# A change to a kernel

A Trainium2 kernel in raw Bass. Each change is traced through the code before it is run; then its result is given, and at the end why.

## The inputs

The reference program's inputs, by name, type and shape:

~~~text
L0_attn_x: float32 [16, 512, 256]
L0_attn_Wr: float32 [256, 256]
L0_attn_Wk: float32 [256, 256]
L0_attn_Wv: float32 [256, 256]
L0_attn_Wo: float32 [256, 256]
L0_attn_W1: float32 [1024, 256]
L0_attn_b1: float32 [1024]
L0_attn_W2: float32 [256, 1024]
L0_attn_b2: float32 [256]
L0_attn_ln1_g: float32 [256]
L0_attn_ln1_b: float32 [256]
L0_attn_ln2_g: float32 [256]
L0_attn_ln2_b: float32 [256]
L0_ffn_We: float32 [8, 256, 256]
L0_ffn_be: float32 [8, 256]
L0_ffn_Wg: float32 [256, 8]
L0_ffn_bg: float32 [8]
~~~

## The kernel

This version passes the check below. Parts that the changes do not touch are left out, as marked.

~~~python
import itertools
from contextlib import ExitStack
import concourse.bass as bass
from concourse import mybir
F32 = mybir.dt.float32
F32R = mybir.dt.float32r
U32 = mybir.dt.uint32
ALU = mybir.AluOpType
ACT = mybir.ActivationFunctionType
P = 128
B, T, D, F, E = 16, 512, 256, 1024, 8
STEPS = 16
N = STEPS * B
CHUNKS = T // STEPS
TILES = N // P
# ... lines 16 to 18 left out
EPS = 1e-5
# ... lines 20 to 30 left out
LAG_S = 3
LAG_Z = 5
LAG_M = 6
LAG_F = 7
LIF_BEATS = CHUNKS + 4
FIRST_STEADY = LAG_F
LAST_FULL = CHUNKS - 1 + LAG_Y
LAST_BEAT = CHUNKS - 1 + LAG_F
FIRST_TAIL = CHUNKS + LAG_S
# ... lines 40 to 59 left out
STACK = ROW_HL + E
# ... lines 61 to 82 left out
class Beat:
    def __init__(self, k):
        self.k = k
    @property
    def edge(self):
        return self.k < FIRST_STEADY or self.k > LAST_FULL
    @property
    def split_y(self):
        return self.k >= FIRST_STEADY and self.has(LAG_RKV)
    @property
    def late(self):
        return self.k > LAST_FULL
    @property
    def ahead(self):
        return self.late and Beat(self.k - 1).late and self.has(LAG_S)
    @property
    def tail(self):
        return self.k >= FIRST_TAIL
    @property
    def last_m(self):
        return self.k == LAST_BEAT - LAG_F + LAG_M
    @property
    def early(self):
        return self.k < FIRST_STEADY
    @property
    def dve_spikes(self):
        return FK if self.edge else 0
    def value(self, per, lag, add=0):
        return per * (self.k - lag) + add
    def has(self, lag):
        return 0 <= self.k - lag < CHUNKS + (lag == LAG_X)
    def lif(self):
        return 0 <= self.k < LIF_BEATS
    def chunk(self, lag):
        return self.value(1, lag)
    def slot(self, lag, slots):
        return (self.k - lag) % slots
    def fills(self, add=0):
        done = lambda lag: min(max(self.k - lag, 0), CHUNKS)
        return 3 * done(LAG_RKV) + 4 * done(LAG_Y) + done(LAG_S) + add
    def w2_fills(self):
        return self.fills(-4 if Beat(self.k - 1).has(LAG_Y) else 0)
    def loads(self, lag, slots):
        return 16 * ((self.k - lag) // slots + 1)
def some(n):
    return n > 0
def build(nc, x_T, x_tok, w_rkv, w_o, w_1, w_2, w_e0, w_e, consts, out):
    with ExitStack() as ctx:
        def sb(name, shape, dt=F32):
            return ctx.enter_context(nc.sbuf_tensor(name, shape, dt))
        def sem(name):
            return ctx.enter_context(nc.semaphore(name))
# ... lines 135 to 147 left out
        neg_half = sb("neg_half", [P, TILES])
# ... lines 149 to 157 left out
        x1n = sb("x1n", [P, TILES, D])
# ... lines 159 to 180 left out
        stats = [sb(f"stats{i}", [P, TILES, 6]) for i in range(4)]
        mv = [sb(f"mv{i}", [P, TILES, 2]) for i in range(4)]
        veps = [sb(f"veps{i}", [P, TILES]) for i in range(4)]
        shift = [sb(f"shift{i}", [P, TILES]) for i in range(4)]
        rstd = [sb(f"rstd{i}", [P, TILES]) for i in range(4)]
        ps_proj = ctx.enter_context(nc.psum_tensor("ps_proj", [P, 2, 2, N], F32))
        ps_attn = ctx.enter_context(nc.psum_tensor("ps_attn", [P, 2, 256], F32))
        ps_zx = ctx.enter_context(nc.psum_tensor("ps_zx", [P, 2, 256], F32))
        ps_e0 = ctx.enter_context(nc.psum_tensor("ps_e0", [P, TILES, 512], F32))
        ps_e = ctx.enter_context(nc.psum_tensor("ps_e", [P, 2, TILES, D], F32))
        consts_loaded = sem("consts_loaded")
        wrkv_loaded = [sem(f"wrkv_loaded{f}") for f in range(3)]
        wrkv_hi_ready, wrkv_lo_ready = sem("wrkv_hi_ready"), sem("wrkv_lo_ready")
        x_hi_ready, x_lo_ready = sem("x_hi_ready"), sem("x_lo_ready")
        xt_lowered = sem("xt_lowered")
        bias_hi_ready, bias_lo_ready = sem("bias_hi_ready"), sem("bias_lo_ready")
        wo_loaded, wo_hi_ready, wo_lo_ready = sem("wo_loaded"), sem("wo_hi_ready"), sem("wo_lo_ready")
        y_hi_ready, y_lo_ready = sem("y_hi_ready"), sem("y_lo_ready")
        raw_loaded = [sem(f"raw_loaded{i}") for i in range(RAW_SLOTS)]
        split_hi, w1_low_ready, low_written = sem("split_hi"), sem("w1_low_ready"), sem("low_written")
        raw_lowered = [sem(f"raw_lowered{i}") for i in range(RAW_SLOTS)]
        xt_loaded = [sem("xt_loaded0"), sem("xt_loaded1")]
        xa_loaded, xb_loaded = sem("xa_loaded"), sem("xb_loaded")
        out_stored, tail_stored = sem("out_stored"), sem("tail_stored")
        vec_set, pool_set = sem("vec_set"), sem("pool_set")
        proj_filled, proj_read = sem("proj_filled"), sem("proj_read")
        lif = sem("lif")
        state_steps = sem("state_steps")
        y_steps, attn_done, ln1_steps = sem("y_steps"), sem("attn_done"), sem("ln1_steps")
        x1n_ready, x1T_done, x1_ready = sem("x1n_ready"), sem("x1T_done"), sem("x1_ready")
        x1_hi_ready, x1_lo_ready = sem("x1_hi_ready"), sem("x1_lo_ready")
        s1_ready = sem("s1_ready")
        z_ready, zT_done, xb_ready = sem("z_ready"), sem("zT_done"), sem("xb_ready")
        ln2_steps, ln3_steps = sem("ln2_steps"), sem("ln3_steps")
        x3T_done, x3_hi_ready, x3_lo_ready = sem("x3T_done"), sem("x3_hi_ready"), sem("x3_lo_ready")
        rstd_ready = [sem(f"rstd_ready{i}") for i in range(4)]
        e0_done, expert_done = sem("e0_done"), sem("expert_done")
        gate_steps, gexp_ready = sem("gate_steps"), sem("gexp_ready")
# ... lines 219 to 224 stand in the diff
        ADDED = 16 * (E // 2 - 1)
        GATES_DONE = 13
        def experts_of(fill):
            if fill == E - 2:
                return (E - 1,), range(TILES)
            first = 1 + 2 * (fill // TILES)
            return (first, first + 1), (fill % TILES,)
        def term_fills(e):
            return min(2 * ((e + 1) // 2), E - 1)
        def pieces_of(p):
            if p < W1_PIECES:
                s = slice(p * PIECE, (p + 1) * PIECE)
# ... lines 237 to 252 left out
        def bias_bank(k):
            return ps_attn if Beat(k).late else ps_zx
        def expert_bank(b, fill):
            if not b.tail:
                return ps_e[:, (b.slot(LAG_M, 2) * (E - 1) + fill) % 2]
            i = ((E - 1) * (b.k - FIRST_TAIL) + fill) % 4
            first = (FIRST_TAIL - LAG_M) * (E - 1) % 2
            return ps_e[:, (first + i) % 2] if i < 2 else ps_proj[:, i - 2]
        def res_of(b):
            return x1n if b.k == LAST_BEAT else xa if b.k == FIRST_TAIL else res
        def run_beats(beat):
            for k in range(LAG_X, LAST_BEAT + 1):
                beat(Beat(k))
        block = ctx.enter_context(nc.Block())
        @block.sync
        def _(sp):
            def load_xt(b):
# ... lines 270 to 272 left out
                sp.dma_start(xt[:, s], x_T[b.chunk(LAG_X)]).then_inc(xt_loaded[s], 16)
            def beat(b):
# ... lines 275 to 286 left out
                if b.k == LAG_X:
                    load_xt(Beat(LAG_X + 1))
                    sp.dma_start(cst[:], consts).then_inc(consts_loaded, 16)
                    sp.dma_start(wo[:], w_o).then_inc(wo_loaded, 16)
                if b.has(LAG_Y - 1):
                    if some(b.value(LN1_STEPS, LAG_Y, 1)):
                        sp.wait_ge(ln1_steps, b.value(LN1_STEPS, LAG_Y, 1))
                    sp.dma_start(xa[:], x_tok[b.chunk(LAG_Y - 1)]).then_inc(xa_loaded, 16)
# ... lines 295 to 301 left out
        def _(pe):
            def split_product(dst, parts):
                mm, n = None, 3 * len(parts)
                i = 0
                for a_hi, a_lo, b_hi, b_lo in parts:
                    for lhs, rhs in ((a_hi, b_hi), (a_lo, b_hi), (a_hi, b_lo)):
                        mm = pe.matmul(dst, lhs, rhs, start=(i == 0), stop=(i == n - 1))
                        i += 1
                return mm
# ... lines 311 to 314 left out
            def rkv(b, f):
# ... lines 316 to 319 left out
                bank = proj_bank(b, f)
                for e in range(2):
# ... lines 322 to 324 left out
                    mm = split_product(ps_proj[:, bank, e, :],
                                       [(wrkv_hi[:, f, cols(k)], wrkv_lo[:, f, cols(k)], x_hi[:, k, :], x_lo[:, k, :])
                                        for k in range(DK)])
                mm.then_inc(proj_filled, 1)
            def attn(b):
# ... lines 330 to 334 left out
                if not b.split_y:
                    for j in range(TILES):
                        for k in range(DK):
                            mm = pe.matmul(ps_attn[:, j, :], y[:, k * N + j * P:k * N + (j + 1) * P],
                                           wo[:, k, :], start=(k == 0), stop=(k == DK - 1))
                else:
# ... lines 341 to 343 left out
                    for j in range(TILES):
                        def tile(k):
                            return slice(k * N + j * P, k * N + (j + 1) * P)
                        mm = split_product(ps_attn[:, j, :], [(y_hi[:, tile(k)], y_lo[:, tile(k)], wo_hi[:, k, :], wo_lo[:, k, :])
                                                              for k in range(DK)])
                mm.then_inc(attn_done, 1)
            def transpose4(dst, src_tile, done):
                for i in range(2):
                    for j in range(2):
                        mm = pe.transpose(dst[:, i, j * P:(j + 1) * P], src_tile(i, j), ident)
                mm.then_inc(done, 1)
            def x1_T(b):
                pe.wait_ge(x1n_ready, b.value(1, LAG_Y, 1))
                transpose4(ps_attn, lambda k, j: x1n[:, j, k * P:(k + 1) * P], x1T_done)
# ... lines 358 to 360 left out
            def w2(b, fill):
                bank = proj_bank(b, fill)
                pe.wait_ge(s1_ready, b.value(FK, LAG_S, FK))
                for e in range(DK):
                    for ft in range(FK):
                        for part, wp in enumerate((w2_hi, w2_lo)):
                            c = ft * D + e * P
                            mm = pe.matmul(ps_proj[:, bank, e, :], wp[:, c:c + P], s1[:, ft, :],
                                           start=(ft == 0 and part == 0), stop=(ft == FK - 1 and part == 1))
                mm.then_inc(proj_filled, 1)
            def w1(b, fill0, groups):
                for f in groups:
                    bank = proj_bank(b, fill0 + f)
# ... lines 374 to 376 left out
                    for e in range(2):
                        for k in range(DK):
                            if f == 0 and e == 0:
                                pe.wait_ge(x1_hi_ready, b.value(DK, LAG_Y, k + 1))
                            for wp in (w1_hi, w1_lo):
                                pe.matmul(ps_proj[:, bank, e, :], wp[:, cols(k, e)], x1_hi[:, k, :],
# ... lines 383 to 385 left out
                        for k in range(DK):
                            if f == 0 and e == 0:
                                pe.wait_ge(x1_lo_ready, b.value(DK, LAG_Y, k + 1))
                            mm = pe.matmul(ps_proj[:, bank, e, :], w1_hi[:, cols(k, e)], x1_lo[:, k, :],
                                           start=False, stop=(k == DK - 1))
                    mm.then_inc(proj_filled, 1)
# ... lines 392 to 394 left out
            def expert0(b):
# ... lines 396 to 398 left out
                for j in range(TILES):
                    mm = split_product(ps_e0[:, j, 0:D + E],
                                       [(*x3_tile(b, LAG_M, k, j), we0_hi[:, k * (D + E):(k + 1) * (D + E)],
                                         we0_lo[:, k * (D + E):(k + 1) * (D + E)]) for k in range(DK)])
                mm.then_inc(e0_done, 1)
            def expert(b, fill):
                if b.tail and (b.k > FIRST_TAIL or fill > 1):
                    if b.k == FIRST_TAIL and fill < 4:
                        pe.wait_ge(proj_read, b.fills())
                    elif b.last_m and fill == E - 2:
                        pe.wait_ge(last_added, fill - 4 - 1)
                    else:
                        pe.wait_ge(term_ready, b.value(E - 1, LAG_M, fill - 3))
                elif some(b.value(E - 1, LAG_M, fill - 1)):
                    pe.wait_ge(term_ready, b.value(E - 1, LAG_M, fill - 1))
                bank = expert_bank(b, fill)
                experts, tiles = experts_of(fill)
                rows = slice(experts[0] - 1, experts[-1])
                for j in tiles:
# ... lines 418 to 424 stand in the diff
                    pe.wait_ge(fin_steps, b.value(FIN_STEPS, LAG_F, 1))
                for j in range(TILES):
                    mm = pe.transpose(ps_attn[0:STACK, j, 0:P], gate_parts[:, j, :].bitcast(F32), ident)
                mm.then_inc(gateT_done, 1)
            def biases(b):
                pe.wait_ge(gateT_ready, b.value(1, LAG_M, 1))
                if b.has(LAG_Z) and not b.late:
                    pe.wait_ge(x3_lo_ready, b.value(1, LAG_Z, 1))
                if b.k == LAG_M:
                    pe.wait_ge(bias_lo_ready, 1)
                for j in range(TILES):
                    mm = pe.matmul(bias_bank(b.k)[:, j, :], gate_T[:, j, :], bias_stack[:], start=True, stop=True)
                mm.then_inc(bias_done, 1)
            def z_T(b):
                pe.wait_ge(z_ready, b.value(2, LAG_Z, 2))
                if Beat(b.k - 1).late:
                    pe.wait_ge(x3_lo_ready, b.value(1, LAG_Z))
                elif b.has(LAG_F):
                    pe.wait_ge(fin_steps, b.value(FIN_STEPS, LAG_F, 1))
# ... lines 444 to 451 left out
            def tail(b):
                for part in (0, 1, 2, 3):
                    expert(b, part)
                if b.last_m:
# ... lines 456 to 467 left out
                after = Beat(b.k + 1)
# ... lines 469 to 471 left out
            def beat(b):
# ... lines 473 to 482 left out
                if b.has(LAG_M) and b.k > LAG_M and not Beat(b.k - 1).late:
# ... lines 484 to 533 left out
                if b.k == LAG_M - 1:
                    pe.wait_ge(low_written, PIECES - W1_PIECES)
                    expert0(Beat(LAG_M))
                    for part in (0, 1):
                        expert(Beat(LAG_M), part)
# ... lines 539 to 543 left out
                if b.has(LAG_M):
# ... lines 545 to 549 left out
                    after = Beat(b.k + 1)
# ... lines 551 to 559 left out
        def _(act):
            def copy(out_, in_):
                return nc.scalar.activation(out_, in_, ACT.Identity)
            def negative(out_, in_):
                return nc.scalar.activation(out_, in_, ACT.Identity, scale=-1.0)
            def to_lif(b, fill, col, tiles, bias, scale=1.0):
                bank = b.fills(fill) % 2
                dst = U[:, (b.k + 1) % 2, :, :]
                act.wait_ge(proj_filled, b.fills(fill + 1))
                if bias is None:
                    v = dst[:, :, col:col + tiles * B].rearrange("p t (g b) -> p g t b", b=B)
                    copy(v, ps_proj[:, bank, 0:tiles, :].rearrange("p g (t b) -> p g t b", b=B)).then_inc(proj_read, 1)
                    return
                for e in range(tiles):
                    last = nc.scalar.activation(dst[:, :, col + e * B:col + (e + 1) * B],
                                                ps_proj[:, bank, e, :].rearrange("p (t b) -> p t b", b=B),
                                                ACT.Identity, bias=cst[:, bias + e:bias + e + 1], scale=scale)
                last.then_inc(proj_read, 1)
            def read_x1(b):
# ... lines 579 to 586 left out
                for dst, done in ((x1_hi[:], x1_hi_ready), (x1[:, slot], x1_ready)):
                    for k in range(DK):
                        nc.scalar.activation(dst[:, k, :], ps_attn[:, k, :], ACT.Identity,
                                             bias=cst[:, C_BE1 + k:C_BE1 + k + 1],
                                             scale=cst[:, C_G1 + k:C_G1 + k + 1]).then_inc(done, 1)
            def read_expert(b, fill):
                act.wait_ge(expert_done, b.value(E - 1, LAG_M, fill + 1))
                experts, tiles = experts_of(fill)
                bank = expert_bank(b, fill)
                for e in experts:
                    if e == 1:
                        if some(b.value(FIN_STEPS, LAG_M + 1)):
                            act.wait_ge(fin_steps, b.value(FIN_STEPS, LAG_M + 1))
# ... lines 600 to 603 left out
                for e in experts:
                    for j in tiles:
                        dst = odd_sum[:, b.slot(LAG_M, 2), j, :] if e == 1 else term[:, e - 2, j * D:(j + 1) * D]
                        src = bank[:, e - experts[0] if len(experts) == 2 else j, :]
                        last = nc.scalar.activation(dst, src, ACT.Identity,
                                                    scale=gate[:, b.slot(LAG_M, 2), j, e:e + 1])
# ... lines 610 to 618 left out
            def normalised(ln, dst, src):
                for j in range(TILES):
                    last = nc.scalar.activation(dst[:, j, :], src[:, j, :], ACT.Identity,
                                                bias=shift[ln][:, j:j + 1], scale=rstd[ln][:, j:j + 1])
                return last
            def read_x3(b):
                act.wait_ge(x3T_done, b.value(1, LAG_Z, 1))
                if some(b.value(E - 1, LAG_Z + 2, E - 1)):
                    act.wait_ge(expert_done, b.value(E - 1, LAG_Z + 2, E - 1))
# ... lines 628 to 640 left out
            def norm_x1(b):
                act.wait_ge(ln1_steps, b.value(LN1_STEPS, LAG_Y, LN1_STEPS))
                normalised(0, x1n, x1n).then_inc(x1n_ready, 1)
            def norm_x3(b):
                act.wait_ge(ln3_steps, b.value(LN3_STEPS, LAG_Z, LN3_STEPS))
                if b.has(LAG_M):
                    act.wait_ge(e0_added, b.value(2, LAG_M, 2))
                if some(b.value(1, LAG_Z)):
                    act.wait_ge(x3T_done, b.value(1, LAG_Z))
                normalised(2, x3, w).then_inc(x3_ready, 1)
            def weigh(b):
                act.wait_ge(gate_steps, b.value(GATE_STEPS, LAG_M, 7))
                nc.scalar.activation(gexp[:], gdiff[:], ACT.Exp).then_inc(gexp_ready, 1)
            def turned_gates(b):
                act.wait_ge(gateT_done, b.value(1, LAG_M, 1))
                if some(b.value(1, LAG_M)):
# ... lines 657 to 662 stand in the diff
                act.dma_start(out[b.chunk(LAG_F)], res_of(b)[:]).then_inc(tail_stored if b.tail else out_stored, 16)
            def tail(b):
                if b.has(LAG_M):
                    weigh(b)
                    for part in (0, 1):
                        read_expert(b, part)
                if b.has(LAG_Z):
                    for part in (2, 3):
                        read_expert(b, part)
                    norm_x3(b)
                if b.has(LAG_M):
                    turned_gates(b)
                if b.has(LAG_Z):
                    read_expert(b, 4)
                    read_x3(b)
                    if b.k == FIRST_TAIL + 1:
                        leave(Beat(FIRST_TAIL))
                    for part in (5, 6):
                        read_expert(b, part)
                if b.k > FIRST_TAIL:
                    leave(b)
            def beat(b):
# ... lines 685 to 771 left out
                        act.wait_ge(wrkv_loaded[f], 16)
                        negative(wrkv_hi[:, f, :], wrkv_raw[:, f, :]).then_inc(wrkv_hi_ready, 1)
                if not b.has(LAG_Y):
                    for p in pieces_in(b.k)[:1 if b.k == LAG_X else E]:
                        weight_high(p)
                if b.has(LAG_X) and b.k > LAG_X + 1:
                    low_x(b)
                if b.has(LAG_M):
                    for part in (4, 5, 6):
                        read_expert(b, part)
                        if part == 4 and b.has(LAG_Z) and b.late:
                            read_x3(b)
                if b.has(LAG_F):
# ... lines 785 to 791 stand in the diff
            def spikes_view(slot, tile, tiles):
                return U[:, slot, :, tile * B:(tile + tiles) * B]
            def lif_part(b, c0, c1):
                s = b.k % 2
                done = lif
                before = b.value(2 * STEPS, 0)
                def membrane(t):
                    if some(before + 2 * t):
                        dve.wait_ge(done, before + 2 * t)
                    v.scalar_tensor_tensor(out=U[:, s, t, c0:c1], in0=V[:, c0:c1], scalar=0.5,
                                           in1=U[:, s, t, c0:c1], op0=ALU.mult, op1=ALU.add).then_inc(done, 1)
                def reset(t):
                    dve.wait_ge(done, before + 2 * t + 1)
                    u = U[:, s, t, c0:c1]
                    v.scalar_tensor_tensor(out=V[:, c0:c1], in0=u, scalar=THRESHOLD, in1=u,
                                           op0=ALU.is_lt, op1=ALU.mult).then_inc(done, 1)
# ... lines 808 to 810 left out
            def z_sum(b, k):
# ... lines 812 to 816 left out
                v.scalar_tensor_tensor(out=z[:, k, :].rearrange("p (t b) -> p t b", b=B), in0=s2,
                                       scalar=THRESHOLD,
                                       in1=x1[:, b.slot(LAG_Z, 4), k, :].rearrange("p (t b) -> p t b", b=B),
                                       op0=ALU.is_ge, op1=ALU.add).then_inc(z_ready, 1)
            def state_step(b, n):
# ... lines 822 to 830 left out
                elif part == 1:
                    op = v.scalar_tensor_tensor(out=kv[:, steps, :], in0=U[:, b.k % 2, steps, DK * B:2 * DK * B],
                                                scalar=THRESHOLD, in1=kv[:, steps, :],
                                                op0=ALU.is_ge, op1=ALU.mult)
                else:
# ... lines 836 to 838 left out
                    op = v.scalar_tensor_tensor(out=h[:, t, :], in0=h[:, (t - 1) % STEPS, :], scalar=DECAY,
                                                in1=kv[:, t, :], op0=ALU.mult, op1=ALU.add)
                op.then_inc(state_steps, 1)
            def state_in_lif(b, slot):
                if not 0 <= b.k < CHUNKS:
# ... lines 844 to 849 left out
            def y_stage(b, step):
                if step < STATE_TAIL:
                    state_step(Beat(b.k - LAG_Y), STATE_STEPS - STATE_TAIL + step)
# ... lines 853 to 856 left out
                for k in range(DK):
                    v.scalar_tensor_tensor(out=y[:, k * N:(k + 1) * N].rearrange("p (t b) -> p t b", b=B),
                                           in0=spikes_view((b.k - 1) % 2, k, 1), scalar=THRESHOLD,
                                           in1=h[:, :, k * B:(k + 1) * B],
                                           op0=ALU.is_ge, op1=ALU.mult).then_inc(y_steps, 1)
            def bn_stats(ln, j, src, steps):
                v.bn_stats(stats[ln][:, j, :], src).then_inc(steps, 1)
            def bn_aggr(b, ln, steps, per, lag, done):
                after(steps, per, lag, b, done)
                for j in range(TILES):
                    v.bn_aggr(mv[ln][:, j, :], stats[ln][:, j, :]).then_inc(steps, 1)
            def mean_shift(b, ln, steps, lag):
                dve.wait_ge(rstd_ready[ln], b.value(2, lag, 2))
                v.scalar_tensor_tensor(out=shift[ln][:], in0=mv[ln][:, :, 0], scalar=-1.0, in1=rstd[ln][:],
                                       op0=ALU.mult, op1=ALU.mult).then_inc(steps, 1)
            def ln1_sum(b):
# ... lines 873 to 876 left out
                v.tensor_tensor(x1n[:], xa[:], ps_attn[:], ALU.add).then_inc(ln1_steps, 1)
            def ln2_scale(b, j):
                if j == 0 and some(b.value(1, LAG_Z)):
                    dve.wait_ge(x3_ready, b.value(1, LAG_Z))
                v.scalar_tensor_tensor(out=w[:, j, :], in0=ps_zx[:, j, :], scalar=mv[1][:, j, 0:1],
                                       in1=ln2_gain, op0=ALU.subtract, op1=ALU.mult).then_inc(ln2_steps, 1)
            def ln2_add(b, j):
                v.scalar_tensor_tensor(out=w[:, j, :], in0=w[:, j, :], scalar=rstd[1][:, j:j + 1],
                                       in1=xb[:, j, :], op0=ALU.mult, op1=ALU.add).then_inc(ln2_steps, 1)
# ... lines 886 to 892 left out
            def x3_low(b):
                dve.wait_ge(x3_hi_ready, b.value(1, LAG_Z, 1))
                s = b.slot(LAG_Z, 2)
                if some(b.value(E - 1, LAG_Z + 2, E - 1)):
                    dve.wait_ge(expert_done, b.value(E - 1, LAG_Z + 2, E - 1))
                v.tensor_tensor(x3_lo[:, s], ps_zx[:], x3_hi[:, s].bitcast(F32),
                                ALU.subtract).then_inc(x3_lo_ready, 1)
            def gate_stage(b, step):
                gslot = b.slot(LAG_M, 2)
                chain = lambda n: after(gate_steps, GATE_STEPS, LAG_M, b, n)
# ... lines 903 to 906 left out
                if step == 1:
                    chain(1)
                    for j in range(TILES):
                        v.max(top[:, j, :], logit[:, j, :]).then_inc(gate_steps, 1)
                if step == 2:
                    chain(3)
                    for j in range(TILES):
                        v.max_index(top_at[:, j, :], top[:, j, :], logit[:, j, :]).then_inc(gate_steps, 1)
                if step == 3:
                    chain(5)
# ... lines 917 to 920 left out
                if step == 4:
                    chain(6)
# ... lines 923 to 926 left out
                if step == 5:
                    dve.wait_ge(gexp_ready, b.value(1, LAG_M, 1))
                    v.tensor_scalar(gden[:], gexp[:], -1.0, -1.0, ALU.mult, ALU.add).then_inc(gate_steps, 1)
                if step == 6:
                    chain(9)
                    v.reciprocal(gweight[:, :, 0], gden[:]).then_inc(gate_steps, 1)
                if step == 7:
                    chain(10)
                    v.tensor_tensor(gweight[:, :, 1], gexp[:], gweight[:, :, 0], ALU.mult).then_inc(gate_steps, 1)
                if step == 8:
                    chain(11)
                    both = lambda tile: tile[:].rearrange("p j k -> p (j k)").unsqueeze(2).to_broadcast([P, 2 * TILES, E])
                    chosen_rows = chosen[:].rearrange("p j k e -> p (j k) e")
                    v.tensor_tensor(chosen_rows, chosen_rows, both(gweight), ALU.mult).then_inc(gate_steps, 1)
                if step == 9:
                    chain(12)
                    if some(b.value(E - 1, LAG_M + 2, E - 1)):
                        dve.wait_ge(term_ready, b.value(E - 1, LAG_M + 2, E - 1))
                    v.tensor_tensor(gate[:, gslot], chosen[:, :, 0, :], chosen[:, :, 1, :],
                                    ALU.add).then_inc(gate_steps, 1)
                if step == 10:
                    chain(GATES_DONE)
                    if some(b.value(1, LAG_M)):
                        dve.wait_ge(gateT_done, b.value(1, LAG_M))
                    for row in (ROW_HH, ROW_HL):
                        last = v.tensor_copy(gate_parts[:, :, row:row + E], gate[:, gslot])
                    last.then_inc(gate_steps, 1)
                if step == 11:
                    chain(GATES_DONE + 1)
                    v.tensor_tensor(gate_parts[:, :, ROW_LH:ROW_LH + E], gate[:, gslot],
                                    gate_parts[:, :, 0:E].bitcast(F32), ALU.subtract).then_inc(gate_steps, 1)
            def add_e0(b, j):
                if j == 0:
                    dve.wait_ge(gate_steps, b.value(GATE_STEPS, LAG_M, GATES_DONE))
                    if some(b.value(FIN_STEPS, LAG_M + 1)):
                        dve.wait_ge(fin_steps, b.value(FIN_STEPS, LAG_M + 1))
                v.scalar_tensor_tensor(out=acc[:, b.slot(LAG_M, 2), j, :], in0=ps_e0[:, j, 0:D],
# ... lines 964 to 982 stand in the diff
                    if n > 0:
                        dve.wait_ge(first_added, fill - 1)
                    op = v.scalar_tensor_tensor(out=total[:, j, :], in0=bank[:, n, :],
                                                scalar=gate[:, b.slot(LAG_M, 2), j, e:e + 1], in1=total[:, j, :],
                                                op0=ALU.mult, op1=ALU.add)
                    if n == 0:
                        op.then_inc(first_added, 1)
                op.then_inc(last_added, 1)
            def fin_stage(b, step):
                chain = lambda n: after(fin_steps, FIN_STEPS, LAG_F, b, n)
                if step == 0:
                    dve.wait_ge(bias_done, b.value(1, LAG_F, 1))
                    dve.wait_ge(term_ready, b.value(E - 1, LAG_F, E - 1))
                    last_term = term[:, E - 3, 0:PIECE].rearrange("p (j d) -> p j d", j=TILES)
                    v.tensor_tensor(last_term, last_term, bias_bank(b.k - 1)[:], ALU.add).then_inc(fin_steps, 1)
                if step == 1:
                    dve.wait_ge(even_added, b.value(ADDED, LAG_F, ADDED))
                    dve.wait_ge(odd_added, b.value(ADDED, LAG_F, ADDED))
                    stored = b.value(16, LAG_F, -16 if b.k == FIRST_TAIL + 1 else 0)
                    if b.k > FIRST_TAIL + 1:
                        dve.wait_ge(tail_stored, 16 * (b.k - FIRST_TAIL))
                    elif some(stored):
                        dve.wait_ge(out_stored, stored)
# ... lines 1006 to 1018 stand in the diff
            def split_w1(b, slot):
                if slot >= 0 and slot % 8 == 5 and slot // 8 < len(pieces_in(b.k - 1)):
                    p = pieces_in(b.k - 1)[slot // 8]
                    if not negated(p):
                        _, hi, lo, n = pieces_of(p)
                        dve.wait_ge(split_hi, p + 1)
                        v.tensor_tensor(lo, term[:, p % RAW_SLOTS, 0:n], hi.bitcast(F32),
                                        ALU.subtract).then_inc(w1_low_ready, 1)
            def x_low_second():
                dve.wait_ge(x_hi_ready, 2)
                v.scalar_tensor_tensor(out=x_lo[:], in0=xt[:, 1], scalar=-1.0, in1=x_hi[:].bitcast(F32),
                                       op0=ALU.mult, op1=ALU.subtract).then_inc(x_lo_ready, 1)
            def bias_low():
                dve.wait_ge(bias_hi_ready, 1)
                rows = slice(ROW_HL, STACK)
                v.scalar_tensor_tensor(out=bias_stack[rows, :], in0=bias_raw[rows, :], scalar=-1.0,
                                   in1=bias_stack[rows, :].bitcast(F32), op0=ALU.mult, op1=ALU.subtract).then_inc(bias_lo_ready, 1)
            def next_sum(b):
                dve.wait_ge(lif, b.value(2 * STEPS, 0, 2 * STEPS))
                z_sum(Beat(b.k + 1), 0)
                z_sum(Beat(b.k + 1), 1)
            def tail(b):
# ... lines 1041 to 1045 left out
                if b.k == FIRST_TAIL:
                    fin_stage(b, 0)
# ... lines 1048 to 1052 left out
                for j in range(TILES):
                    bn_stats(1, j, ps_zx[:, j, :], ln2_steps)
                    lif_next(1)
                bn_aggr(b, 1, ln2_steps, LN2_STEPS, LAG_Z, 2)
# ... lines 1057 to 1060 left out
                if b.k > FIRST_TAIL:
                    fin_stage(Beat(b.k - 1), 4)
                    fin_stage(b, 0)
# ... lines 1064 to 1072 left out
                for j in range(TILES):
                    bn_stats(2, j, w[:, j, :], ln3_steps)
                bn_aggr(b, 2, ln3_steps, LN3_STEPS, LAG_Z, 2)
# ... lines 1076 to 1083 left out
                if not b.lif():
                    for step in (1, 2, 3):
                        fin_stage(b, step)
                x3_low(b)
                if Beat(b.k + 1).has(LAG_Z):
                    next_sum(b)
                if b.lif():
                    for step in (1, 2, 3):
                        fin_stage(b, step)
                else:
                    fin_stage(b, 4)
            def last_experts(b):
                fin_stage(b, 0)
# ... lines 1097 to 1104 left out
                fin_stage(b, 1)
                fin_stage(b, 2)
                add_expert(b, 4)
                fin_stage(b, 3)
                total = acc[:, b.slot(LAG_M, 2)]
                dve.wait_ge(second_added, 16)
                dve.wait_ge(last_added, 3)
                v.tensor_tensor(total, total, odd_sum[:, b.slot(LAG_M, 2)], ALU.add).then_inc(last_added, 1)
                add_expert(b, 5)
                fin_stage(b, 4)
                dve.wait_ge(bias_done, b.value(1, LAG_M, 1))
                dve.wait_ge(last_added, 5)
                v.tensor_tensor(total, total, bias_bank(b.k)[:], ALU.add).then_inc(last_added, 1)
                add_expert(b, 6)
            def side(b, slot):
# ... lines 1120 to 1125 left out
                at = STEADY if not b.edge else FIRST_Y if b.k == LAG_Y else FILL_S if b.k == LAG_S + 1 else FILL if b.early else LAST_S if Beat(b.k + 1).tail else DRAIN
# ... lines 1127 to 1144 left out
                if b.has(LAG_F) and slot == (at["fin_sum"] if not b.late or Beat(b.k - 1).late else -1):
                    fin_stage(b, 0)
                if b.has(LAG_Z):
                    for j in range(TILES):
                        if slot == at["ln2_stats"][j]:
                            if j == 0:
                                dve.wait_ge(zT_done, b.value(1, LAG_Z, 1))
                            bn_stats(1, j, ps_zx[:, j, :], ln2_steps)
                    if slot == at["ln2_aggr"]:
                        bn_aggr(b, 1, ln2_steps, LN2_STEPS, LAG_Z, 2)
                if b.has(LAG_Y):
                    if slot == at["ln1_sum"]:
                        ln1_sum(b)
                    for j in range(TILES):
                        if slot == at["ln1_stats"][j]:
                            if j == 0:
                                after(ln1_steps, LN1_STEPS, LAG_Y, b, 1)
                            bn_stats(0, j, x1n[:, j, :], ln1_steps)
                    if slot == at["ln1_aggr"]:
                        bn_aggr(b, 0, ln1_steps, LN1_STEPS, LAG_Y, 3)
# ... lines 1165 to 1172 left out
                if b.has(LAG_Z):
# ... lines 1174 to 1184 left out
                    if slot == at["ln3_stats"]:
                        after(ln2_steps, LN2_STEPS, LAG_Z, b, 8)
                        bn_stats(2, 0, w[:, 0, :], ln3_steps)
                        bn_stats(2, 1, w[:, 1, :], ln3_steps)
                    if slot == at["ln3_aggr"]:
                        bn_aggr(b, 2, ln3_steps, LN3_STEPS, LAG_Z, 2)
# ... lines 1191 to 1196 left out
                if b.has(LAG_F):
                    if slot == at["fin_add"]:
                        fin_stage(b, 1)
                    if slot == at["fin_stats"]:
                        fin_stage(b, 2)
                    if slot == at["fin_aggr"]:
                        fin_stage(b, 3)
                if b.has(LAG_Z) and slot == at["x3_low"]:
                    x3_low(b)
                if slot == 2 * STEPS - 1 and Beat(b.k + 1).tail:
                    next_sum(b)
                if b.has(LAG_F) and slot == at["fin_shift"]:
                    fin_stage(b, 4)
            def lif_columns(b):
                has = [0 <= b.k - lag < CHUNKS for lag in (0, 2, 4)]
                edges = [0, COL_H1, COL_H2, COLS]
                return edges[has.index(True)], edges[3 - has[::-1].index(True)]
            def spikes_h1(b, ft):
                if ft == 0 and some(b.w2_fills()):
                    dve.wait_ge(proj_filled, b.w2_fills())
                v.tensor_scalar(s1[:, ft, :].rearrange("p (t b) -> p t b", b=B),
                                U[:, (b.k - 1) % 2, :, COL_H1 + ft * B:COL_H1 + (ft + 1) * B],
                                THRESHOLD, None, ALU.is_ge).then_inc(s1_ready, 1)
            def beat(b):
                if 0 < b.k <= LIF_BEATS:
                    dve.wait_ge(lif, b.value(2 * STEPS, 0))
                if b.has(LAG_Z) and b.tail:
                    tail(b)
                    return
                if b.last_m:
# ... lines 1227 to 1234 stand in the diff
                    c0, c1 = lif_columns(b)
                    if some(b.fills()):
                        dve.wait_ge(proj_read, b.fills())
                    membrane, reset = lif_part(b, c0, c1)
                    for t in range(STEPS):
                        membrane(t)
                        side(b, 2 * t)
                        reset(t)
                        side(b, 2 * t + 1)
                else:
                    for slot in range(2 * STEPS):
                        side(b, slot)
# ... lines 1247 to 1250 left out
            v.scalar_tensor_tensor(out=x_lo[:], in0=xt[:, 0], scalar=-1.0, in1=x_hi[:].bitcast(F32),
                                   op0=ALU.mult, op1=ALU.subtract).then_inc(x_lo_ready, 1)
            for f in range(3):
                dve.wait_ge(wrkv_hi_ready, f + 1)
                v.scalar_tensor_tensor(out=wrkv_lo[:, f, :], in0=wrkv_raw[:, f, :], scalar=-1.0,
                                       in1=wrkv_hi[:, f, :].bitcast(F32),
                                       op0=ALU.mult, op1=ALU.subtract).then_inc(wrkv_lo_ready, 1)
# ... lines 1258 to 1260 left out
        def _(pool):
            g = nc.gpsimd
            def reciprocal_std(b, ln, steps, per, lag, done):
                pool.wait_ge(steps, b.value(per, lag, done))
                g.tensor_scalar(veps[ln][:], mv[ln][:, :, 1], EPS, None, ALU.add).then_inc(rstd_ready[ln], 1)
                pool.wait_ge(rstd_ready[ln], b.value(2, lag, 1))
                g.tensor_tensor(rstd[ln][:], veps[ln][:], neg_half[:], ALU.pow).then_inc(rstd_ready[ln], 1)
# ... lines 1268 to 1279 left out
            def lower_x(b):
                pool.wait_ge(x_hi_ready, b.value(1, LAG_X, 1))
                g.dma_start(xt[:, b.slot(LAG_X, 2)].rearrange("p k n -> p (k n)"),
                            x_hi[:].bitcast(F32).rearrange("p k n -> p (k n)"),
                            accum_op=ALU.add).then_inc(xt_lowered, 16)
            def lower_weight(p):
                _, hi, _, n = pieces_of(p)
                pool.wait_ge(split_hi, p + 1)
                g.dma_start(term[:, p % RAW_SLOTS, 0:n], hi.bitcast(F32), accum_op=ALU.add).then_inc(raw_lowered[p % RAW_SLOTS], 16)
            def add_even(b, lag, e):
# ... lines 1290 to 1294 left out
                g.dma_start(acc[:, b.slot(lag, 2)].rearrange("p j d -> p (j d)"), term[:, e - 2, 0:PIECE],
                            accum_op=ALU.add).then_inc(even_added, 16)
            def add_odd(b, lag, e):
# ... lines 1298 to 1300 left out
                if e == E - 1:
                    pool.wait_ge(fin_steps, b.value(FIN_STEPS, lag, 1))
                g.dma_start(odd_sum[:, b.slot(lag, 2)].rearrange("p j d -> p (j d)"), term[:, e - 2, 0:PIECE],
                            accum_op=ALU.add).then_inc(odd_added, 16)
            def add_bias(b):
                pool.wait_ge(xb_loaded, b.value(16, LAG_Z, 16))
                g.dma_start(xb[:], x_tok[b.chunk(LAG_Z)], accum_op=ALU.add).then_inc(xb_ready, 16)
            def beat(b):
                has_y, has_z, has_m, has_f = (b.has(lag) for lag in (LAG_Y, LAG_Z, LAG_M, LAG_F))
# ... lines 1310 to 1315 left out
                if has_z and b.late and not Beat(b.k - 1).late:
                    add_bias(b)
                if has_f:
                    add_even(b, LAG_F, 4)
                    add_odd(b, LAG_F, 5)
# ... lines 1321 to 1328 left out
                if has_f:
                    add_even(b, LAG_F, 6)
                if has_z and not b.early and not b.late:
                    reciprocal_std(b, 1, ln2_steps, LN2_STEPS, LAG_Z, 4)
                if has_f:
                    add_odd(b, LAG_F, 7)
                if b.has(LAG_X) and b.k > LAG_X + 1:
                    lower_x(b)
                if has_z:
                    reciprocal_std(b, 2, ln3_steps, LN3_STEPS, LAG_Z, 4)
                if has_m:
                    add_even(b, LAG_M, 2)
                if b.late and Beat(b.k + 1).has(LAG_Z):
                    add_bias(Beat(b.k + 1))
                if has_f:
                    reciprocal_std(b, 3, fin_steps, FIN_STEPS, LAG_F, 6)
                if has_m:
                    add_odd(b, LAG_M, 3)
                if Beat(b.k + 1).tail:
                    add_even(b, LAG_M, 4)
                    add_odd(b, LAG_M, 5)
# ... lines 1350 to 1355 stand in the diff
                    add_even(b, LAG_F, 6)
                    add_odd(b, LAG_F, 7)
                if b.last_m:
                    pool.wait_ge(term_ready, b.value(E - 1, LAG_M, 2))
                    g.dma_start(odd_sum[:, b.slot(LAG_M, 2)].rearrange("p j d -> p (j d)"), term[:, 0, 0:PIECE],
                                accum_op=ALU.add).then_inc(second_added, 16)
                if b.has(LAG_Z):
                    reciprocal_std(b, 2, ln3_steps, LN3_STEPS, LAG_Z, 4)
                    add_even(b, LAG_M, 2)
                    if Beat(b.k + 1).has(LAG_Z):
                        add_bias(Beat(b.k + 1))
                if b.has(LAG_Z):
                    add_odd(b, LAG_M, 3)
                    add_even(b, LAG_M, 4)
                if b.k == FIRST_TAIL:
                    add_odd(b, LAG_M, 5)
                if b.k > FIRST_TAIL:
                    pool.wait_ge(res_ready, b.value(1, LAG_F))
                reciprocal_std(b, 3, fin_steps, FIN_STEPS, LAG_F, 6)
                if b.has(LAG_Z) and b.k > FIRST_TAIL:
                    add_odd(b, LAG_M, 5)
            g.memset(neg_half[:], -0.5).then_inc(pool_set, 1)
            pool.wait_ge(pool_set, 1)
            run_beats(beat)
def kernel(**inputs):
# ... lines 1381 to 1385 left out
    by_time = x.transpose(1, 0, 2).reshape(CHUNKS, N, D)
# ... lines 1387 to 1396 left out
        wide(np.arange(E, dtype=np.float32)), np.eye(P, dtype=np.float32),
        wide(a["L0_attn_ln2_g"]), wide(a["L0_attn_ln2_b"]), wide(a["L0_attn_ln2_b"]), bias_rows], axis=1)
    arrays = {
        "x_T": np.concatenate([by_time.transpose(0, 2, 1).reshape(CHUNKS, DK, P, N).transpose(0, 2, 1, 3),
                               np.zeros((1, P, DK, N), np.float32)]),
        "x_tok": by_time.reshape(CHUNKS, TILES, P, D).transpose(0, 2, 1, 3),
# ... lines 1403 to 1415 left out
    out = nc.dram_tensor("out", (CHUNKS, P, TILES, D), F32, kind="ExternalOutput").ap()
# ... lines 1417 to 1420 left out
~~~

## The check

Each version is built for the chip and then run in the instruction-level simulator with its race detector on. The run must end, and the outputs must be finite and agree with the reference within bounds. A version can fail by a data race, a semaphore race, a deadlock, NaN or inf, wrong values, a read of memory that it has not written, or a refusal by the build. The simulator fills memory that was never written with NaN and refuses most reads of bytes that still belong to an earlier tile.

## Change 1, to the kernel above

~~~diff
--- before.py
+++ after.py
@@ -219,6 +219,8 @@
         gateT_done, gateT_ready, bias_done = sem("gateT_done"), sem("gateT_ready"), sem("bias_done")
         e0_added, term_ready = sem("e0_added"), sem("term_ready")
         first_added, last_added, second_added = sem("first_added"), sem("last_added"), sem("second_added")
+        tile_done, tile_steps = [sem(f"tile_done{j}") for j in range(TILES)], [sem(f"tile_steps{j}") for j in range(TILES)]
+        tile_rstd, tile_left = [sem(f"tile_rstd{j}") for j in range(TILES)], [sem(f"tile_left{j}") for j in range(TILES)]
         even_added, odd_added = sem("even_added"), sem("odd_added")
         fin_steps, x3_ready, res_ready = sem("fin_steps"), sem("x3_ready"), sem("res_ready")
         Y_STEPS, LN1_STEPS, LN2_STEPS, LN3_STEPS, GATE_STEPS, FIN_STEPS = 2, 6, 8, 5, 15, 7
@@ -418,7 +420,10 @@
                     dst = bank if len(experts) == 2 else bank[:, j:j + 1, :]
                     mm = split_product(dst, [(*x3_tile(b, LAG_M, k, j), we_hi[:, rows, k * D:(k + 1) * D],
                                               we_lo[:, rows, k * D:(k + 1) * D]) for k in range(DK)])
-                mm.then_inc(expert_done, 1)
+                    if b.last_m and len(experts) == 1:
+                        mm.then_inc(tile_done[j], 1)
+                if len(experts) == 2 or not b.last_m:
+                    mm.then_inc(expert_done, 1)
             def gates_T(b):
                 pe.wait_ge(gate_steps, b.value(GATE_STEPS, LAG_M, GATE_STEPS))
                 if Beat(b.k - 1).late:
@@ -657,6 +662,14 @@
                     act.wait_ge(bias_done, b.value(1, LAG_M))
                 copy(gate_T[:], ps_attn[0:STACK, :, 0:P]).then_inc(gateT_ready, 1)
             def leave(b):
+                if b.k == LAST_BEAT:
+                    for j in range(TILES):
+                        act.wait_ge(tile_steps[j], 4)
+                        nc.scalar.activation(x1n[:, j, :], x1n[:, j, :], ACT.Identity, bias=shift[3][:, j:j + 1],
+                                             scale=rstd[3][:, j:j + 1]).then_inc(tile_left[j], 1)
+                        act.wait_ge(tile_left[j], 1)
+                        act.dma_start(out[b.chunk(LAG_F)][:, j, :], x1n[:, j, :]).then_inc(tail_stored, 16)
+                    return
                 act.wait_ge(fin_steps, b.value(FIN_STEPS, LAG_F, FIN_STEPS))
                 normalised(3, res_of(b), res_of(b)).then_inc(res_ready, 1)
                 act.wait_ge(res_ready, b.value(1, LAG_F, 1))
@@ -785,7 +798,7 @@
                     leave(b)
             run_beats(beat)
             act.wait_ge(out_stored, 16 * (FIRST_TAIL - LAG_F))
-            act.wait_ge(tail_stored, 16 * (CHUNKS - FIRST_TAIL + LAG_F))
+            act.wait_ge(tail_stored, 16 * (CHUNKS - FIRST_TAIL + LAG_F - 1 + TILES))
         @block.vector
         def _(dve):
             v = nc.vector
@@ -964,19 +977,23 @@
                                        scalar=gate[:, b.slot(LAG_M, 2), j, 0:1], in1=x3[:, j, :],
                                        op0=ALU.mult, op1=ALU.add).then_inc(e0_added, 1)
             def add_expert(b, fill):
-                dve.wait_ge(expert_done, b.value(E - 1, LAG_M, fill + 1))
                 experts, tiles = experts_of(fill)
                 bank = expert_bank(b, fill)
                 total = acc[:, b.slot(LAG_M, 2)]
+                if fill < E - 2:
+                    dve.wait_ge(expert_done, b.value(E - 1, LAG_M, fill + 1))
                 if fill == 2:
                     dve.wait_ge(e0_added, b.value(2, LAG_M, 2))
                 else:
                     dve.wait_ge(last_added, {3: 1, 4: 2, 5: 4, 6: 6}[fill])
                 if fill == E - 2:
                     for j in tiles:
+                        dve.wait_ge(tile_done[j], 1)
                         v.scalar_tensor_tensor(out=res_of(Beat(b.k + 1))[:, j, :], in0=bank[:, j, :],
                                                scalar=gate[:, b.slot(LAG_M, 2), j, experts[0]:experts[0] + 1],
-                                               in1=total[:, j, :], op0=ALU.mult, op1=ALU.add).then_inc(fin_steps, 1)
+                                               in1=total[:, j, :], op0=ALU.mult, op1=ALU.add).then_inc(tile_steps[j], 1)
+                        dve.wait_ge(tile_steps[j], 1)
+                        v.bn_stats(stats[3][:, j, :], x1n[:, j, :]).then_inc(tile_steps[j], 1)
                     return
                 j, = tiles
                 for n, e in enumerate(experts):
@@ -1006,13 +1023,10 @@
                     v.tensor_tensor(res_of(b)[:], acc[:, b.slot(LAG_F, 2)], odd_sum[:, b.slot(LAG_F, 2)],
                                     ALU.add).then_inc(fin_steps, 1)
                 if step == 2:
+                    chain(2)
                     for j in range(TILES):
-                        if b.k == LAST_BEAT or j == 0:
-                            chain(2 if b.k < LAST_BEAT else j + 1)
                         bn_stats(3, j, res_of(b)[:, j, :], fin_steps)
                 if step == 3:
-                    if b.k == LAST_BEAT:
-                        dve.wait_ge(res_ready, b.value(1, LAG_F))
                     bn_aggr(b, 3, fin_steps, FIN_STEPS, LAG_F, 4)
                 if step == 4:
                     mean_shift(b, 3, fin_steps, LAG_F)
@@ -1227,8 +1241,14 @@
                     last_experts(b)
                     return
                 if b.k == LAST_BEAT:
-                    for step in (2, 3, 4):
-                        fin_stage(b, step)
+                    dve.wait_ge(res_ready, b.value(1, LAG_F))
+                    for j in range(TILES):
+                        dve.wait_ge(tile_steps[j], 2)
+                        v.bn_aggr(mv[3][:, j, :], stats[3][:, j, :]).then_inc(tile_steps[j], 1)
+                    for j in range(TILES):
+                        dve.wait_ge(tile_rstd[j], 2)
+                        v.scalar_tensor_tensor(out=shift[3][:, j:j + 1], in0=mv[3][:, j, 0:1], scalar=-1.0, in1=rstd[3][:, j:j + 1],
+                                               op0=ALU.mult, op1=ALU.mult).then_inc(tile_steps[j], 1)
                     return
                 side(b, -1)
                 if b.lif():
@@ -1350,6 +1370,13 @@
                 for p in lowered_in(b.k + 1):
                     lower_weight(p)
             def tail(b):
+                if b.k == LAST_BEAT:
+                    for j in range(TILES):
+                        pool.wait_ge(tile_steps[j], 3)
+                        g.tensor_scalar(veps[3][:, j:j + 1], mv[3][:, j, 1:2], EPS, None, ALU.add).then_inc(tile_rstd[j], 1)
+                        pool.wait_ge(tile_rstd[j], 1)
+                        g.tensor_tensor(rstd[3][:, j:j + 1], veps[3][:, j:j + 1], neg_half[:, 0:1], ALU.pow).then_inc(tile_rstd[j], 1)
+                    return
                 if b.has(LAG_Z):
                     reciprocal_std(b, 1, ln2_steps, LN2_STEPS, LAG_Z, 4)
                 if b.k < LAST_BEAT:
~~~

### Trace

1. The hunks, in order.
- 219: eight new semaphores, `tile_done[j]`, `tile_steps[j]`, `tile_rstd[j]`, `tile_left[j]`.
- 418: PE `expert`; in the `last_m` beat the single-expert fill increments `tile_done[j]` per tile and no longer increments `expert_done`.
- 657: ACT `leave` at `LAST_BEAT` normalises and stores `x1n[:, j, :]` tile by tile, 16 on `tail_stored` each.
- 785: final `tail_stored` count.
- 964: DVE `add_expert`; the `expert_done` wait is kept for `fill < E - 2` only; fill 6 waits on `tile_done[j]`, reads `bank[:, j, :]`, writes `x1n`, then `bn_stats` into `stats[3]`.
- 1006: `fin_stage` steps 2 and 3 lose their `LAST_BEAT` branches.
- 1227: DVE at `LAST_BEAT` runs `bn_aggr` and the shift per tile.
- 1350: POOL `tail` at `LAST_BEAT` computes `veps[3]`, `rstd[3]` per tile and returns.

2. Numbers. N = 16·16 = 256, TILES = 2, CHUNKS = 512/16 = 32. FIRST_TAIL = 35, LAST_BEAT = 38, `last_m` holds at k = 38 − 7 + 6 = 37. `experts_of(6)` returns `(7,)` and `range(2)`; fills 0 to 5 return two experts and one tile. So the changed path is fill 6 of beat 37, and then beat 38. Beats up to 36 keep one `expert_done` increment per fill.

3. The destination of fill 6 at k = 37. `b.tail` is true. `i = (7·2 + 6) % 4 = 0`, `first = 29·7 % 2 = 1`, so `expert_bank` gives `ps_e[:, 1]`, shape [128, 2, 256] fp32. `ps_e` is [P, 2, TILES, D]: 2·2·256·4 = 4096 bytes a partition, and each `ps_e[:, s]` is 2·256·4 = 2048 bytes. The PSUM tensors total 4096 + 2048 + 2048 + 4096 + 4096 = 16384 bytes, all eight banks, each size a multiple of 2048. Hence `ps_e[:, 1]` is one whole bank: tile 0 at bytes 0 to 1023, tile 1 at bytes 1024 to 2047, all 128 partitions.

4. PE writes. `dst = bank[:, j:j + 1, :]`, and `split_product` issues 3·DK matmuls per tile. The operands slice `k * D:(k + 1) * D` over k-tiles of D = 256, which points to DK = 2 and six matmuls a tile; the definition of DK is left out. The last matmul of tile 0 carries `tile_done[0]`. The matmuls of tile 1 follow in the same loop with no `pe.wait_ge` between the tiles.

5. DVE reads. In `add_expert(b, 6)` the waits before the j = 0 read are now `last_added >= 6` and `dve.wait_ge(tile_done[j], 1)`. For j = 0, `in0=bank[:, 0, :]` is read once `tile_done[0]` is 1. Is that read kept apart from the PE writes into `bank[:, 1, :]`? The removed wait was `expert_done >= 7·31 + 7 = 224`, incremented by the last matmul of tile 1, which put both tiles before either read. Now the first link from tile 1's matmuls to DVE is `tile_done[1]`, waited on after the j = 0 read. In the other direction PE waits on nothing that this read increments: its wait before fill 6 is `last_added >= 6 − 4 − 1 = 1`, and `tile_steps` has no PE waiter.

6. Could `last_added >= 6` order it indirectly? The sixth increment comes from the add of `bias_bank(b.k)`, after `bias_done >= 32`. The Trainium skill, page "PSUM — Partial Sum Buffer", states that matmuls complete in program order, so if PE issued `biases` after fill 6, `bias_done` would cover tile 1. The PE order in beat 37 lies in lines 456 to 467, left out. Counting what is printed: `biases` needs `gateT_ready`, which needs gate step 11 on DVE, and fill 6 needs `last_added >= 1` from `add_expert(b, 2)`; neither forces `biases` behind fill 6. No printed line therefore orders the j = 0 read against tile 1's writes.

7. Does it matter that the bytes differ? The same skill page says that two engines on one bank and quadrant collide also at disjoint columns, and that guarding goes by bank and quadrant, not by address. Here PE writes and DVE reads all four quadrants of one bank. `start=True` on tile 1's first matmul clears only the written-bits of that bank, so tile 0's finished sums keep their data; the fault is the unordered bank access, not the values.

8. The dropped `expert_done` increment. The final total becomes 223. `read_x3` and `x3_low` wait for `7·(k − 7) + 7` under `has(LAG_Z)`, k ≤ 36, at most 210. ACT `tail` at k = 37 has `has(LAG_Z)` false (37 − 5 = 32), so only `read_expert` parts 0 and 1 run, waiting for 218 and 219. `add_expert` fills 2 to 5 wait for 220 to 223. All are reached; no waiter on 224 is printed.

9. The per-tile chain. `tile_steps[j]`: 1 after the add, 2 after `bn_stats`, 3 after `bn_aggr`, 4 after the shift. POOL waits for 3, raises `tile_rstd[j]` to 1 and 2; DVE waits for 2; ACT waits for 4. Each increment is issued behind a wait on the previous value, directly or through `tile_rstd`, so every wait has one possible source. Both `bn_aggr` precede both shifts on DVE, and POOL needs only the former: no cycle.

10. Reuse of `stats[3]`, `mv[3]`, `veps[3]`, `rstd[3]`, `shift[3]` from beat 37. The new `bn_stats` overwrites `stats[3]`, last read by `bn_aggr` in `fin_stage(b, 3)`. `fin_stage(b, 4)` waits `rstd_ready[3]`, which POOL raised after `fin_steps` reached 6, so that read is complete. At beat 38 DVE waits `res_ready >= 31`, raised by `normalised` in `leave(Beat(37))`, which itself waited for all of beat 37's `fin_steps`. That covers the old readers of `mv[3]`, `shift[3]` and `rstd[3]`. POOL's removed `res_ready` wait is inherited through `tile_steps[j] >= 3`.

11. Column j of `veps[3]` and `rstd[3]` is written before its read, and `neg_half[:, 0:1]` was set behind `pool_set`. All GpSimd operands are SBUF, [128, 1] fp32. `bias` and `scale` are [128, 1] slices. Nothing there is illegal or unwritten.

12. `tail_stored`. Tail stores: beats 35, 36, 37 at 16 each, beat 38 two of 16, total 80. New wait: 16·(32 − 35 + 7 − 1 + 2) = 80, the full count. The DVE wait `tail_stored >= 16·(37 − 35) = 32` at k = 37 precedes every beat-38 store through `tile_steps`. Each new store follows `tile_left[j] >= 1`, so it reads the normalised tile.

13. `fin_stage` step 2 now always does `chain(2)` once, which equals the old behaviour for k < 38, and beat 38 no longer calls it. The `fin_steps` total loses beat 38's seven; the printed waiters for that beat were `leave` and `reciprocal_std`, both bypassed by the early returns.

14. Weighing. Semaphore counts, reuse and operands close. One fault stays open: DVE reading `ps_e[:, 1, 0, :]` at the end of beat 37 while PE may still write `ps_e[:, 1, 1, :]` in the same bank, with no printed line ordering them. It could be closed only by the left-out PE order of step 6, or missed if bank sharing is judged by bytes. The forecast is a PSUM bank conflict reported as a data race.

Verdict before the run: it fails with a data race (chance of passing: 36 in 100).

### Result

The version failed with a data race.

~~~text
PsumBankConflict: PSUM bank conflict (core 0): DVE READ(ps_e) and the earlier PE WRITE(ps_e) both use PSUM bank 7, partitions 0-31, and nothing orders them: the earlier instruction is PE instruction #6561 and engine DVE is only synchronized with PE instructions through #6555.
Prior Instruction I-7944 :  PE Matmult out=[dt.float32@ps_e_set+768:[[1024, 128], [1, 256]]] in=[dt.float32r@we_lo_set+3328:[[3584, 128], [1, 256]], dt.float32r@x3_hi_set+896:[[1024, 128], [1, 128]]] start_tensor_calc=False stop_tensor_calc=True tile_size=(128, 128) tile_position=(0, 0)  update:S[tile_done1]++1
Current Instruction I-18382 : DVE TensorScalarPtr wait:S[tile_done0]>=1 out=[dt.float32@x1n_set:[[512, 128], [1, 256]]] in=[dt.float32@ps_e_set+512:[[1024, 128], [1, 256]], dt.float32@gate_set+23:[[32, 128], [1, 1]], dt.float32@acc_set+512:[[1024, 128], [1, 256]]] op0=AluOpType.mult reverse0=False op1=AluOpType.add reverse1=False apply_transpose=False is_tensor_scalar_addr=False is_scalar_tensor_tensor=True is_tensor_tensor_scan=False negate_second_output=False  update:S[tile_steps0]++1
~~~

## Trying a fix

Steps 5 to 7 found it: PE #6561 writes tile 1, DVE's `tile_done0` read reaches only #6555, both in bank 7. The tiles need separate banks. `ps_e0` gives each tile one, free after `last_added >= 1`; waiting for `tile_done[1]` first would undo the split.

~~~diff
--- before.py
+++ after.py
@@ -256,4 +256,6 @@
             return ps_attn if Beat(k).late else ps_zx
         def expert_bank(b, fill):
+            if b.last_m and fill == E - 2:
+                return ps_e0[:, :, 0:D]
             if not b.tail:
                 return ps_e[:, (b.slot(LAG_M, 2) * (E - 1) + fill) % 2]
~~~

Both PE and DVE take the bank from `expert_bank`, so tile 0 moves to bank 4 and tile 1 to bank 5. The wait `last_added >= 1` follows `add_expert(b, 2)`, which waits for both `e0_added` increments, so the old readers are done; no expert 0 follows beat 37. No space is added. The remaining risk is a left-out reader of `ps_e0` or a hidden fault in the per-tile chain; both look unlikely. Chance of passing: 87 in 100.

The patched version passed the check.

The run confirms that fill 6 with one bank per tile passes, though the patched version was not run on a chip. The patch cures the fault, adds no wait, and gives up no printed overlap between tile 1's matmuls and the first tile's read. That no expert 0 follows beat 37, and that no other reader of `ps_e0` remains, rests partly on left-out lines. Another place would be `ps_e[:, 0]` for tile 1, with a wait for fill 3's reader.

## Why change 1 failed

The rule is stated in the Trainium skill, page "PSUM — Partial Sum Buffer": accesses by two engines to one bank and quadrant must be kept apart, even at disjoint columns. Before the change, the `expert_done` wait for 224 put both tiles' matmuls before either read.

A chip would be harmed whenever the two accesses overlap (not run). By that page the run raises `PSUM_COLLISION` with status 1004, and colliding reads mostly return wrong data.

The trace in hindsight. Step 5 decided it, on the bank size from step 3 and the rule in step 7. Step 4 inferred DK = 2 from a left-out definition; the distance #6561 − #6555 = 6 matches six matmuls a tile. Step 6 rested on the left-out PE order, and the message settles that doubt: no wait before the read, `bias_done` included, covered tile 1. The doubt in step 14, whether sharing is judged by bytes, is settled too: offsets 512 and 768 with 256 elements each are disjoint, yet the bank is reported. Step 13's list of waiters is incomplete: in the old beat 38 DVE itself also waited on `fin_steps`, through `chain` in `fin_stage` step 2 and `after` in `bn_aggr`; those waits went with its `fin_stage` calls. Steps 8 and 13 counted printed waiters alone; the patched version keeps those lines and ran to its end in the simulator.

To carry over. When one completion semaphore over several matmul outputs is split into per-tile semaphores, compute the PSUM bank of each tile. If two tiles share a 2 KiB bank and quadrant, check that the read of the first is ordered against the PE writes of the next.
